# A change to a kernel

A Trainium2 kernel in raw Bass. Each change is traced through the code before it is run; then its result is given, and at the end why.

## The inputs

The reference program's inputs, by name, type and shape:

~~~text
x: float32 [2, 1024, 256]
ctx_768: float32 [2, 64, 192]
mask_BxS2_bk0: bool [2, 64]
L0_xattn_ln_x_g: float32 [192]
L0_xattn_ln_x_b: float32 [192]
L0_xattn_ln_l_g: float32 [256]
L0_xattn_ln_l_b: float32 [256]
L0_xattn_qn_g: float32 [64]
L0_xattn_kn_g: float32 [64]
L0_xattn_Wq: float32 [256, 256]
L0_xattn_Wkv: float32 [512, 192]
L0_xattn_Wlkv: float32 [512, 256]
L0_xattn_Wo: float32 [256, 256]
L0_xattn_bo: float32 [256]
L0_ffn_gate_w: float32 [8, 256]
L0_ffn_expert_gate: float32 [8, 704, 256]
L0_ffn_expert_up: float32 [8, 704, 256]
L0_ffn_expert_down: float32 [8, 256, 704]
L0_ffn_shared_gate: float32 [704, 256]
L0_ffn_shared_up: float32 [704, 256]
L0_ffn_shared_down: float32 [256, 704]
L1_xattn_Wq: float32 [256, 256]
L1_xattn_Wk: float32 [256, 192]
L1_xattn_Wv: float32 [256, 192]
L1_xattn_Wo: float32 [256, 256]
L1_xattn_bo: float32 [256]
L1_ffn_Wg: float32 [256, 8]
L1_ffn_W1: float32 [8, 256, 1024]
L1_ffn_b1: float32 [8, 1024]
L1_ffn_W2: float32 [8, 1024, 256]
L1_ffn_b2: float32 [8, 256]
~~~

## The kernel

This version passes the check below. Parts that the changes do not touch are left out, as marked.

~~~python
from contextlib import ExitStack
import numpy as np
import concourse.bass as bass
from concourse import mybir
ALU = mybir.AluOpType
ACT = mybir.ActivationFunctionType
AX = mybir.AxisListType
F32 = mybir.dt.float32
F32R = mybir.dt.float32r
BF16 = mybir.dt.bfloat16
I32 = mybir.dt.int32
U32 = mybir.dt.uint32
U8 = mybir.dt.uint8
ds = bass.ds
P = 128
B = 2
S = 1024
T = B * S
TILES = T // P
GT = 4
GROUPS = TILES // GT
GPB = GROUPS // B
D = 256
KC = D // P
C = 64
DC = 192
KX = 2
PX = DC // KX
H = 4
HD = 64
KT = S // P + 1
KEYS = KT * P
CTX0 = S
PIECE = KEYS // 3
BIG = 1.0e30
LN_EPS = 1e-5
RMS_EPS = 1e-8
RT_SHIFTED, RT_PICKED, RT_PADDED = 2, 17, 58
R1_GATES, R1_FLAGS, R1_CHOSEN = 2, 8, 25
UNITS = H * GT
E = 8
F = 704
FA = 384
FB = F - FA
FT = 6
FW = 2 * KC * F + FT * D
SHARED = TILES
LEAST = 2
ROUTED = 2 * T // P + LEAST * E
CHOSEN = T * 2 // E
CT = CHOSEN // P
# ... lines 52 to 55 left out
CUTS = 4
CUT = FW1 // CUTS
BITS = 30
ROUNDS = BITS // 2
XG = D + E
COUNT_FROM_ONE = "tx yst ys1 srch ev_d ev_a ring0 ring1 lgc h_s ye x1a y1e yb1 shf".split()
def ring_uses():
    uses, before, bank = {}, [0, 0], 0
    def use(key, b):
        uses[key] = b, before[b]
        before[b] += 1
        return 1 - b
# ... lines 68 to 80 left out
USES, RING = ring_uses()
def build(nc, ap, out):
    ctx = ExitStack()
    with ctx:
        def sb(name, shape, dt=F32, scope=ctx):
            return scope.enter_context(nc.sbuf_tensor(name, shape, dt))
        def sem(name):
            return ctx.enter_context(nc.semaphore(name))
        psum = ctx.enter_context(nc.psum_tensor("psum", [P, 8, 512], F32))
# ... lines 90 to 92 left out
        ident_r = sb("ident_r", [P, P], F32R)
        neg_half = sb("neg_half", [P, 4 * H * GT * 2])
        zeros = sb("zeros", [P, D])
        stat = sb("stat", [P, TILES, 6])
# ... lines 97 to 107 left out
        wo_l = sb("wo_l", [P, H, D], F32R, att)
        qk_gain = sb("qk_gain", [P, 2 * D], F32, att)
        bo = sb("bo", [P, D], F32, att)
        ln_g = sb("ln_g", [P, KC], F32, att)
# ... lines 112 to 118 left out
        lnl = sb("lnl", [P, GT, KC, P], F32R, prj)
        qkv = sb("qkv", [P, GT, 3 * D], F32, prj)
        sq = sb("sq", [P, 2, 2 * D], F32, prj)
        ssq = sb("ssq", [P, GT, 2 * H], F32, prj)
        rms = sb("rms", [P, GT, 2 * H], F32, prj)
        parts = sb("parts", [P, 2, 3 * H, P], F32R, prj)
        prj.close()
        raw = ExitStack()
        wqkv = sb("wqkv", [P, KC, 3 * D], F32, raw)
        wkvx = sb("wkvx", [PX, KX, 2 * D], F32, raw)
        wkvx_h = sb("wkvx_h", [PX, KX, 2 * D], F32R, raw)
        wkvx_l = sb("wkvx_l", [PX, KX, 2 * D], F32R, raw)
        wo = sb("wo", [P, H, D], F32, raw)
        xc = sb("xc", [P, DC], F32, raw)
        xcn = sb("xcn", [P, DC], F32, raw)
        cf = sb("cf", [PX, KX, P], F32, raw)
        ch = sb("ch", [PX, KX, P], F32R, raw)
        cl = sb("cl", [PX, KX, P], F32R, raw)
        lnx_g = sb("lnx_g", [PX, KX], F32, raw)
        lnx_b = sb("lnx_b", [PX, KX], F32, raw)
        ckv = sb("ckv", [P, 2 * D], F32, raw)
        csq = sb("csq", [P, D], F32, raw)
        cstat = sb("cstat", [P, 6], F32, raw)
        cmv = sb("cmv", [P, 2], F32, raw)
        crs = sb("crs", [P, 1], F32, raw)
        cms = sb("cms", [P, H], F32, raw)
        cparts = sb("cparts", [P, 2 * H, P], F32R, raw)
        mask_u8 = sb("mask_u8", [1, B * C], U8, raw)
        mask_f = sb("mask_f", [1, B * C], F32, raw)
        raw.close()
        act_ = ExitStack()
        qs = sb("qs", [P, H, GT * P], F32R, act_)
# ... lines 151 to 192 left out
        before = sb("before", [P, P], F32, moe)
# ... lines 194 to 279 left out
        rows1 = nc.dram_tensor("token_rows", [T, XG], F32, kind="Internal").ap()
        rows = nc.dram_tensor("expert_rows", [(ROUTED + TILES) * P, D], F32, kind="Internal").ap()
        results = nc.dram_tensor("expert_results", [(ROUTED + TILES) * P, D], F32, kind="Internal").ap()
        names = """x_in consts w_in ident0 ident1 identr cst stat_s aggr_s veps rstd_s xn_s xt_s tp lnf_s
            lnh_s lnl_s qkv_s raw_s sq_s ss_s rms0 rms_s nrm_s ng_s hi_s lo_s vh_s vl_s t12 ev_a
            ev_d wsp_h wsp_l mask_s c_dve c_act c_pool c_pe qs_s sc_s mx_s exp_s rc_s pt_s ph_s
            ring0 ring1 ol_s sr_s o_s oh_s y_s xb_s ones_s zero_s zeroed gw_in xs0_s tp0 xnT_s lg_s
            lgc rt rt_e rt_pe tbl scat wr_in ws_h ws_l tx xbi xh_s xl_s gu si_s h_s th hh_s hl_s yo
            ye yst got0 got1 out0 a1_in a1_h a1_l zk c1_pe c1_act c1_dve vsc xs1_s tp1 x1h x1l q1
            q1h q1l sc1 mx1 sb1 e1 sm1 rc1 pn1 pt1 p1h p1l o1 o1h o1l y1 x1a x1b v_in vs_hs vs_ls
            b_in k1c r1 r1_e srch cmpd cnt met own hots hot_pe found_s cnd shf best cns eno row1 ga0
            ga1 xe_t xe_hs xe_ls h1 gl_s gh_s gls gval_s y1e yb1 ys1 sadd""".split()
        s = {n: sem(n) for n in names}
# ... lines 293 to 295 left out
        def projected(engine, b):
            engine.wait_ge(s["vl_s"], (b + 1) * (GPB * GT))
            engine.wait_ge(s["ev_a"], 1 + (b + 1) * (GPB * 6))
            engine.wait_ge(s["ev_d"], 1 + (b + 1) * (GPB * 6))
        def attention_done(engine):
            for bank in range(2):
                engine.wait_ge(s[f"ring{bank}"], 1 + GROUPS * RING[bank])
        @block.sync
        def _(sp):
            for name in COUNT_FROM_ONE:
                sp.sem_inc(s[name], 1)
            for g in range(GROUPS):
                sp.dma_start(x[:, g * GT:(g + 1) * GT, :], x_tiled[:, g * GT:(g + 1) * GT, :]).then_inc(s["x_in"], 16)
# ... lines 309 to 312 left out
            sp.dma_start(ln_b[:], ap["ln_b"]).then_inc(s["consts"], 16)
            sp.dma_start(qk_gain[:], ap["qk_gain"].partition_broadcast(P)).then_inc(s["consts"], 16)
            sp.dma_start(bo[:], ap["bo0"].partition_broadcast(P)).then_inc(s["consts"], 16)
            sp.dma_start(mask_u8[:], ap["mask"]).then_inc(s["consts"], 16)
# ... lines 317 to 329 left out
            def load_block(m):
                sp.wait_ge(s["tx"], 1 + m + SHARED)
                sp.dma_start(xb[:], rows[ds(m * P, P), :]).then_inc(s["xbi"], 16)
# ... lines 333 to 355 left out
            sp.wait_ge(s["row1"], 32)
            with sp.Fori(1, E) as w:
                sp.wait_ge(s["vs_ls"], w * CUTS)
                sp.dma_start(v_raw[:], ap["experts1"][ds(w, 1)].rearrange("o p c -> p (o c)")).then_inc(s["v_in"], 16)
        @block.gpsimd
        def _(pool):
            pool.memset(zeros[:], 0.0).then_inc(s["zero_s"], 1)
            pool.memset(ident[:], 0.0).then_inc(s["ident0"], 1)
            pool.memset(neg_half[:], -0.5).then_inc(s["cst"], 1)
            pool.wait_ge(s["ident0"], 1)
            pool.affine_select(out=ident[:], in_=ident[:], compare_op=ALU.not_equal, fill=1.0, base=0,
                               pattern=[[-1, P]], channel_multiplier=1).then_inc(s["ident1"], 1)
            pool.memset(mask_rows[:], 0.0).then_inc(s["cst"], 1)
            pool.memset(first_row[:], 0.0).then_inc(s["cst"], 1)
            pool.wait_ge(s["cst"], 3)
            pool.memset(mask_rows[0:1, :, PIECE - P:], -BIG).then_inc(s["cst"], 1)
            pool.memset(first_row[0:1], 1.0).then_inc(s["cst"], 1)
            pool.wait_ge(s["consts"], 8 * 16)
            pool.tensor_scalar(qk_gain[:, 0:D], qk_gain[:, 0:D], HD ** -0.5, None, ALU.mult).then_inc(s["cst"], 1)
            pool.wait_ge(s["cst"], 6)
            pool.wait_ge(s["c_dve"], 2)
            pool.tensor_scalar(crs[:], cmv[:, 1:2], LN_EPS, None, ALU.add).then_inc(s["c_pool"], 1)
            pool.wait_ge(s["c_pool"], 1)
            pool.tensor_tensor(crs[:], crs[:], neg_half[:, 0:1], ALU.pow).then_inc(s["c_pool"], 1)
            def inverse_std(n):
                pool.wait_ge(s["aggr_s"], TILES * (n + 1))
                pool.tensor_scalar(rstd[:], mean_var[:, :, 1], LN_EPS, None, ALU.add).then_inc(s["veps"], 1)
                pool.wait_ge(s["veps"], n + 1)
                pool.tensor_tensor(rstd[:], rstd[:], neg_half[:, 0:TILES], ALU.pow).then_inc(s["rstd_s"], 1)
            pool.wait_ge(s["wsp_h"], 3)
            pool.tensor_tensor(wkvx_l[:], wkvx[:], wkvx_h[:].bitcast(F32), ALU.subtract).then_inc(s["wsp_l"], 1)
            pool.tensor_tensor(wqkv_l[:], wqkv[:], wqkv_h[:].bitcast(F32), ALU.subtract).then_inc(s["wsp_l"], 1)
            pool.tensor_tensor(wo_l[:], wo[:], wo_h[:].bitcast(F32), ALU.subtract).then_inc(s["wsp_l"], 1)
            pool.wait_ge(s["c_dve"], 6)
            pool.tensor_scalar(cms[:], cms[:], 1.0 / HD, RMS_EPS ** 2, ALU.mult, ALU.max).then_inc(s["c_pool"], 1)
            pool.wait_ge(s["c_pool"], 3)
            pool.tensor_tensor(cms[:], cms[:], neg_half[:, 0:H], ALU.pow).then_inc(s["c_pool"], 1)
            for n in range(2):
                inverse_std(n)
            pool.wait_ge(s["xn_s"], TILES)
            for t in range(TILES):
                pool.tensor_tensor(x[:, t, :], x[:, t, :], bo[:], ALU.add).then_inc(s["xb_s"], 1)
            with pool.Fori(0, B) as b:
                with pool.Fori(0, GPB) as gg:
                    g = b * GPB + gg
                    for t in range(GT):
                        pool.wait_ge(s["lnh_s"], g * GT + t + 1)
                        pool.tensor_tensor(lnl[:, t], lnf[:, t], lnh[:, t].bitcast(F32), ALU.subtract).then_inc(s["lnl_s"], 1)
                    pool.wait_ge(s["ss_s"], (g + 1) * GT)
                    pool.sem_inc(s["met"], 1)
                    pool.tensor_scalar(rms[:], ssq[:], 1.0 / HD, RMS_EPS ** 2, ALU.mult, ALU.max).then_inc(s["rms0"], 1)
                    pool.wait_ge(s["rms0"], g + 1)
                    pool.tensor_tensor(rms[:], rms[:], neg_half[:, 0:2 * H * GT].rearrange("p (t h) -> p t h", t=GT),
                                       ALU.pow).then_inc(s["rms_s"], 1)
                    for t in range(GT):
                        pool.wait_ge(s["nrm_s"], g * GT + t + 1)
                        pool.tensor_tensor(qkv[:, t, 0:2 * D], qkv[:, t, 0:2 * D], qk_gain[:], ALU.mult).then_inc(s["ng_s"], 1)
                        pool.wait_ge(s["vh_s"], g * GT + t + 1)
                        vt = v[:, ds(gg * GT + t, 1), :, :]
                        pool.tensor_tensor(vt[:, 0, :, HD:P], qkv[:, t, 2 * D:].rearrange("p (h d) -> p h d", h=H),
                                           vt[:, 0, :, 0:HD].bitcast(F32), ALU.subtract).then_inc(s["vl_s"], 1)
                with pool.Fori(0, GPB) as gg:
                    g = b * GPB + gg
                    for h in range(H):
                        pool.wait_ge(s["oh_s"], g * H + h + 1)
                        pool.tensor_tensor(oT_l[:, h, :], oT[:], oT_h[:, h, :].bitcast(F32), ALU.subtract).then_inc(s["ol_s"], 1)
            attention_done(pool)
            pool.memset(ones[:], 1.0).then_inc(s["ones_s"], 1)
            pool.memset(before[:], 1.0).then_inc(s["ones_s"], 1)
            pool.iota(favour[:], pattern=[[0, TILES], [-1, E]], base=E, channel_multiplier=0,
                      allow_small_or_imprecise_dtypes=True).then_inc(s["ones_s"], 1)
            pool.wait_ge(s["ones_s"], 3)
            pool.affine_select(out=before[:], in_=before[:], compare_op=ALU.is_ge, fill=0.0, base=-1,
                               pattern=[[1, P]], channel_multiplier=-1).then_inc(s["ones_s"], 1)
            inverse_std(2)
            def load_weights(w):
                pool.dma_start(w_raw[:], ap["experts0"][ds(w, 1)].rearrange("o p c -> p (o c)")).then_inc(s["wr_in"], 16)
            def split_weights(w, side):
                pool.wait_ge(s["wr_in"], 16 * (w + 1))
                pool.sem_inc(s["met"], 1)
                pool.tensor_copy(w_h[side][:], w_raw[:]).then_inc(s["ws_h"], 1)
                pool.wait_ge(s["ws_h"], w + 1)
                pool.tensor_tensor(w_l[side][:], w_raw[:], w_h[side][:].bitcast(F32), ALU.subtract).then_inc(s["ws_l"], 1)
                pool.wait_ge(s["ws_l"], w + 1)
# ... lines 440 to 451 left out
            with pool.Fori(0, (E - 2) // 2) as p:
                for side in range(2):
                    w = p * 2 + 2 + side
                    done = pool.value_load(table[0:1, 0, ds(w - 1, 1)], min_val=0, max_val=ROUTED)
                    pool.wait_ge(s["yo"], done + SHARED)
                    pool.sem_inc(s["met"], 1)
                    split_weights(w, side)
                    load_weights(w + 1)
            done = pool.value_load(table[0:1, 0, E - 1:E], min_val=0, max_val=ROUTED)
            pool.wait_ge(s["yo"], done + SHARED)
            pool.sem_inc(s["met"], 1)
            split_weights(E, 0)
            total = pool.value_load(table[0:1, 0, E + 1:E + 2], min_val=1, max_val=ROUTED)
            pool.wait_ge(s["yst"], 1 + total * 16)
            pool.sem_inc(s["met"], 1)
            for t in range(TILES):
                for k in range(2):
# ... lines 469 to 503 left out
            def gather(e, side):
                pool.tensor_copy(own[side][:], tokens[:, ds(e, 1), :].rearrange("p o t -> p (o t)")).then_inc(s["own"], 1)
                pool.wait_ge(s["own"], e + 1)
                pool.sem_inc(s["met"], 1)
                for t in range(CT):
                    pool.indirect_dma_start(
                        out=gathered[side][:, t, :], out_offset=None, in_=rows1,
                        in_offset=bass.IndirectOffsetOnAxis(ap=own[side][:, t:t + 1], axis=0),
                        bounds_check=T - 1, oob_is_err=False).then_inc(s[f"ga{side}"], 16)
# ... lines 513 to 515 left out
            def expert(e, side, last):
                pool.wait_ge(s["sadd"], 16 + e * (CT * 16))
                if not last:
                    pool.wait_ge(s["ys1"], 1 + e * CT)
                    pool.sem_inc(s["met"], 1)
                    gather(e + 1, 1 - side)
                pool.wait_ge(s["ys1"], 1 + (e + 1) * CT)
                pool.sem_inc(s["met"], 1)
                for t in range(CT):
                    pool.indirect_dma_start(
# ... lines 526 to 535 left out
        def _(act):
            def copy(o, i, name, n=1):
                act.activation(o, i, ACT.Copy).then_inc(s[name], n)
# ... lines 539 to 542 left out
            copy(wqkv_h[:], wqkv[:], "wsp_h")
            copy(wo_h[:], wo[:], "wsp_h")
            act.wait_ge(s["c_dve"], 5)
            copy(ch[:], cf[:], "c_act")
            act.wait_ge(s["c_pe"], 2)
            copy(ckv[:], psum[:, 1, :], "c_act")
            act.wait_ge(s["c_act"], 2)
            act.activation(csq[:], ckv[:, 0:D], ACT.Square).then_inc(s["c_act"], 1)
            copy(v[:, KT - 1, :, 0:HD], ckv[:, D:].rearrange("p (h d) -> p h d", h=H), "c_act")
            act.wait_ge(s["c_dve"], 9)
            khead = ckv[:, 0:D].rearrange("p (h d) -> p h d", h=H).unsqueeze(2).broadcast_to((P, H, 2, HD))
            copy(cparts[:, 0:H, :].rearrange("p h (r d) -> p h r d", r=2), khead, "c_act")
            act.wait_ge(s["c_pe"], 4)
            copy(kT[:, :, 0, CTX0:], psum[:, 2, :].rearrange("p (h k) -> p h k", h=H), "c_act")
            with act.Fori(0, B) as b:
                with act.Fori(0, GPB) as gg:
                    g = b * GPB + gg
                    for t in range(GT):
                        act.wait_ge(s["lnf_s"], (g * GT + t + 1) * KC)
                        copy(lnh[:, t], lnf[:, t], "lnh_s")
                    for t in range(GT):
                        act.wait_ge(s["qkv_s"], g * GT + t + 1)
                        copy(qkv[:, t, :], psum[:, 2 * (t % 2):2 * (t % 2) + 2, :].rearrange("p b c -> p (b c)")[:, 0:3 * D],
                             "raw_s")
                        act.wait_ge(s["raw_s"], g * GT + t + 1)
                        if t >= 2:
                            act.wait_ge(s["ss_s"], g * GT + t - 1)
                        act.activation(sq[:, t % 2, :], qkv[:, t, 0:2 * D], ACT.Square).then_inc(s["sq_s"], 1)
                        vt = v[:, ds(gg * GT + t, 1), :, 0:HD]
                        copy(vt[:, 0], qkv[:, t, 2 * D:].rearrange("p (h d) -> p h d", h=H), "vh_s")
                    def high_parts(t):
                        act.wait_ge(s["ng_s"], g * GT + t + 1)
                        if t >= 2:
                            act.wait_ge(s["t12"], g * 12 + 3 * (t - 1))
                        copy(parts[:, t % 2, 0:H, 0:HD], qkv[:, t, 0:D].rearrange("p (h d) -> p h d", h=H), "hi_s")
                        kk = qkv[:, t, D:2 * D].rearrange("p (h d) -> p h d", h=H).unsqueeze(2).broadcast_to((P, H, 2, HD))
                        copy(parts[:, t % 2, H:2 * H, :].rearrange("p h (r d) -> p h r d", r=2), kk, "hi_s")
                    def evacuate(t):
                        for c in range(3):
                            if (3 * t + c) % 2 == 0:
                                act.wait_ge(s["t12"], g * 12 + 3 * t + c + 1)
                                src = psum[:, 6, :].rearrange("p (h k) -> p h k", h=H)
                                cols = ds(gg * (GT * P) + t * P, P)
                                dst = qT[:, :, cols] if c == 0 else kT[:, :, c - 1, cols]
                                copy(dst, src, "ev_a")
                    high_parts(0)
                    for t in range(GT):
                        if t + 1 < GT:
                            high_parts(t + 1)
                        evacuate(t)
                with act.Fori(0, GPB) as gg:
                    g = b * GPB + gg
                    def exponentials(u):
                        act.wait_ge(s["mx_s"], g * UNITS + u + 1)
                        if u >= 3:
                            act.wait_ge(s["pt_s"], (g * UNITS + u - 2) * 3)
                        z = 3 * (u % 2)
                        act.activation(prob[:, u % 3, :].rearrange("p (c k) -> p c k", c=3), psum[:, z:z + 3, 0:PIECE],
                                       ACT.Exp, bias=neg_max[:, u:u + 1],
                                       accum_out=denom[:, u:u + 1]).then_inc(s["exp_s"], 1)
                    def chunk_high(u, c):
                        act.wait_ge(s["pt_s"], (g * UNITS + u) * 3 + c + 1)
                        n = min(4, KT - 4 * c)
                        copy(pT_h[:, 4 * c:4 * c + n, (u % GT) * P:(u % GT + 1) * P],
                             psum[:, 6 + USES["chunk", u, c][0], 0:n * P].rearrange("p (k c) -> p k c", k=n), "ph_s")
                    def repeated(h):
                        bank, _ = USES["reciprocals", h]
                        act.wait_ge(s["sr_s"], g * H + h + 1)
                        copy(rep_rd[:], psum[:, 6 + bank, :], f"ring{bank}")
                    def out_high(h):
                        bank, before = USES["result", h]
                        act.wait_ge(s[f"ring{bank}"], 1 + g * RING[bank] + before + 1)
                        copy(oT_h[:, h, :], oT[:], "oh_s")
# ... lines 616 to 629 left out
            def gate_logits(layer, xs0, xnT, logit):
                act.wait_ge(s["xn_s"], (3 if layer == 0 else 5) * TILES)
                with act.Fori(0, GROUPS) as g0:
                    g = g0 + layer * GROUPS
                    for t in range(GT):
                        copy(xs0[:, t, :], xn[:, ds(g0 * GT + t, 1), :].rearrange("p o d -> p (o d)"), "xs0_s")
                    for t in range(GT):
                        act.wait_ge(s["tp0"], g * GT + t + 1)
                        copy(xnT[:, t], psum[:, t, 0:D].rearrange("p (k c) -> p k c", k=KC), "xnT_s")
                    act.wait_ge(s["lg_s"], g * GT + GT)
                    copy(logit[:, ds(g0 * GT, GT), :], psum[:, 4, 0:GT * E].rearrange("p (t e) -> p t e", t=GT), "lgc")
# ... lines 641 to 643 left out
            def x_high(n):
                act.wait_ge(s["tx"], 1 + n + 1)
                copy(xbT_h[:], psum[:, 4, 0:D].rearrange("p (k c) -> p k c", k=KC), "xh_s")
            def silus(n):
                for c, (lo, hi) in enumerate(((0, FA), (FA, F))):
                    act.wait_ge(s["gu"], n * 4 + 2 * c + 1)
                    act.activation(silu[:, lo:hi], psum[:, 2 * c, 0:hi - lo], ACT.Silu).then_inc(s["si_s"], 1)
                x_high(n + 1)
            def hidden_high(n):
                for c in range(2):
                    act.wait_ge(s["th"], n * 2 + c + 1)
                    copy(hT_h[:, 3 * c:3 * c + 3, :], psum[:, 5 + c, 0:3 * P].rearrange("p (k c) -> p k c", k=3), "hh_s")
            def store_result(m):
                act.wait_ge(s["yo"], m + (SHARED + 1))
                act.wait_ge(s["yst"], 1 + m * 16)
                copy(y_sb[:], psum[:, 7, 0:D], "ye")
                act.wait_ge(s["ye"], m + (SHARED + 2))
                act.dma_start(results[ds(m * P, P), :], y_sb[:]).then_inc(s["yst"], 16)
# ... lines 662 to 691 left out
            for k in range(KC):
                for hh in range(2):
                    half = slice(hh * C, (hh + 1) * C)
                    head = 2 * k + hh
                    copy(kb_h[half, :, k, head * C:(head + 1) * C],
                         psum[half, 1, k * P:(k + 1) * P].rearrange("p (b c) -> p b c", b=B), "c1_act")
                    copy(vb_h[half, :, k, hh * HD:(hh + 1) * HD],
                         psum[half, 2, :].rearrange("p (b d) -> p b d", b=B)[:, :, head * HD:(head + 1) * HD], "c1_act")
            act.wait_ge(s["c1_dve"], 1 + 4 * KC)
            act.wait_ge(s["c1_act"], 5 + 4 * KC)
            act.wait_ge(s["xn_s"], 4 * TILES)
            with act.Fori(0, B) as b:
                with act.Fori(0, GPB) as gg:
# ... lines 705 to 712 left out
                    for k in range(KC):
                        act.wait_ge(s["q1"], g * KC + k + 1)
                        act.activation(q1_h[:, k, :], psum[:, 4 + k, :], ACT.Copy, scale=HD ** -0.5).then_inc(s["q1h"], 1)
                    for t in range(GT):
                        act.wait_ge(s["sb1"], g * GT + t + 1)
# ... lines 718 to 727 left out
            def rows_high(n, count):
                for t in range(CT):
                    act.wait_ge(s["xe_t"], n * CT + t + 1)
                    copy(xe_h[:, :, t * P:(t + 1) * P], psum[:, 6 + t % 2, 0:D].rearrange("p (k c) -> p k c", k=KC), "xe_hs")
            def weights_high(w, side):
                act.wait_ge(s["v_in"], 16 * (w + 1))
                for c in range(CUTS):
                    cols = slice(c * CUT, (c + 1) * CUT)
                    copy(v_h[side][:, cols], v_raw[:, cols], "vs_hs")
                    yield
# ... lines 738 to 760 left out
        def _(dve):
            def norm(n, src):
                for t in range(TILES):
                    dve.bn_stats(stat[:, t, :], src[:, t, :]).then_inc(s["stat_s"], 1)
                dve.wait_ge(s["stat_s"], TILES * (n + 1))
                for t in range(TILES):
                    dve.bn_aggr(mean_var[:, t, :], stat[:, t, :]).then_inc(s["aggr_s"], 1)
                dve.wait_ge(s["rstd_s"], n + 1)
                for t in range(TILES):
                    dve.tensor_scalar(xn[:, t, :], src[:, t, :], mean_var[:, t, 0:1], rstd[:, t:t + 1],
                                      ALU.subtract, ALU.mult).then_inc(s["xn_s"], 1)
# ... lines 772 to 783 left out
            dve.wait_ge(s["mask_s"], 1)
            dve.wait_ge(s["cst"], 5)
            for b in range(B):
                dve.tensor_scalar(mask_rows[0:1, b, PIECE - P + b * C:PIECE - P + (b + 1) * C], mask_f[:, b * C:(b + 1) * C], 1.0, BIG,
# ... lines 788 to 792 left out
            ck = ckv[:, 0:D].rearrange("p (h d) -> p h d", h=H)
            dve.tensor_tensor(ck, ck, cms[:].unsqueeze(2).broadcast_to((P, H, HD)), ALU.mult).then_inc(s["c_dve"], 1)
            dve.wait_ge(s["c_dve"], 7)
            dve.tensor_tensor(ckv[:, 0:D], ckv[:, 0:D], qk_gain[:, D:], ALU.mult).then_inc(s["c_dve"], 1)
            dve.wait_ge(s["c_act"], 4)
            dve.tensor_tensor(v[:, KT - 1, :, HD:], ckv[:, D:].rearrange("p (h d) -> p h d", h=H),
                              v[:, KT - 1, :, 0:HD].bitcast(F32), ALU.subtract).then_inc(s["c_dve"], 1)
            dve.wait_ge(s["c_act"], 5)
            khead = ck.unsqueeze(2).broadcast_to((P, H, 2, HD))
            dve.tensor_tensor(cparts[:, H:, :].rearrange("p h (r d) -> p h r d", r=2), khead,
                              cparts[:, 0:H, :].rearrange("p h (r d) -> p h r d", r=2).bitcast(F32),
                              ALU.subtract).then_inc(s["c_dve"], 1)
            dve.wait_ge(s["c_pe"], 4)
            dve.tensor_copy(kT[:, :, 1, CTX0:], psum[:, 3, :].rearrange("p (h k) -> p h k", h=H)).then_inc(s["c_dve"], 1)
            dve.wait_ge(s["x_in"], 16 * GROUPS)
            norm(0, x)
            dve.wait_ge(s["xn_s"], TILES)
            norm(1, xn)
            dve.wait_ge(s["xn_s"], 2 * TILES)
            with dve.Fori(0, B) as b:
                with dve.Fori(0, GPB) as gg:
                    g = b * GPB + gg
                    for t in range(GT):
                        dve.tensor_copy(xt[:, t, :], xn[:, ds(g * GT + t, 1), :].rearrange("p o d -> p (o d)")).then_inc(s["xt_s"], 1)
                    for t in range(GT):
                        dve.wait_ge(s["tp"], g * GT + t + 1)
                        for k in range(KC):
                            dve.tensor_scalar(lnf[:, t, k, :], psum[:, 4 + t, k * P:(k + 1) * P], ln_g[:, k:k + 1],
                                              ln_b[:, k:k + 1], ALU.mult, ALU.add).then_inc(s["lnf_s"], 1)
                    for t in range(GT):
                        dve.wait_ge(s["sq_s"], g * GT + t + 1)
                        dve.tensor_reduce(ssq[:, t, :], sq[:, t % 2, :].rearrange("p (h d) -> p h d", d=HD), AX.X,
                                          ALU.add).then_inc(s["ss_s"], 1)
                    dve.wait_ge(s["rms_s"], g + 1)
                    for t in range(GT):
                        qk = qkv[:, t, 0:2 * D].rearrange("p (h d) -> p h d", d=HD)
                        dve.tensor_tensor(qk, qk, rms[:, t, :].unsqueeze(2).broadcast_to((P, 2 * H, HD)),
                                          ALU.mult).then_inc(s["nrm_s"], 1)
                    def low_parts(t):
                        dve.wait_ge(s["hi_s"], (g * GT + t + 1) * 2)
                        dve.tensor_tensor(parts[:, t % 2, 0:H, HD:], qkv[:, t, 0:D].rearrange("p (h d) -> p h d", h=H),
                                          parts[:, t % 2, 0:H, 0:HD].bitcast(F32), ALU.subtract).then_inc(s["lo_s"], 1)
                        kk = qkv[:, t, D:2 * D].rearrange("p (h d) -> p h d", h=H).unsqueeze(2).broadcast_to((P, H, 2, HD))
                        dve.tensor_tensor(parts[:, t % 2, 2 * H:, :].rearrange("p h (r d) -> p h r d", r=2), kk,
                                          parts[:, t % 2, H:2 * H, :].rearrange("p h (r d) -> p h r d", r=2).bitcast(F32),
                                          ALU.subtract).then_inc(s["lo_s"], 1)
                    def evacuate(t):
                        for c in range(3):
                            if (3 * t + c) % 2:
                                dve.wait_ge(s["t12"], g * 12 + 3 * t + c + 1)
                                src = psum[:, 7, :].rearrange("p (h k) -> p h k", h=H)
                                cols = ds(gg * (GT * P) + t * P, P)
                                dst = qT[:, :, cols] if c == 0 else kT[:, :, c - 1, cols]
                                dve.tensor_copy(dst, src).then_inc(s["ev_d"], 1)
                    low_parts(0)
                    for t in range(GT):
                        if t + 1 < GT:
                            low_parts(t + 1)
                        evacuate(t)
                with dve.Fori(0, GPB) as gg:
                    g = b * GPB + gg
                    def maxima(u):
                        dve.wait_ge(s["sc_s"], g * UNITS + u + 1)
                        z = 3 * (u % 2)
                        dve.tensor_reduce(neg_max[:, u:u + 1], psum[:, z:z + 3, 0:PIECE],
                                          AX.XY, ALU.max, negate=True).then_inc(s["mx_s"], 1)
                    def reciprocals(u):
                        dve.wait_ge(s["exp_s"], g * UNITS + u + 1)
                        dve.reciprocal(rdenom[:, u:u + 1], denom[:, u:u + 1]).then_inc(s["rc_s"], 1)
                    def chunk_low(u, c):
                        bank, _ = USES["chunk", u, c]
                        n = min(4, KT - 4 * c)
                        cols = slice((u % GT) * P, (u % GT + 1) * P)
                        dve.wait_ge(s["ph_s"], (g * UNITS + u) * 3 + c + 1)
                        dve.tensor_tensor(pT_l[:, 4 * c:4 * c + n, cols],
                                          psum[:, 6 + bank, 0:n * P].rearrange("p (k c) -> p k c", k=n),
                                          pT_h[:, 4 * c:4 * c + n, cols].bitcast(F32), ALU.subtract).then_inc(s[f"ring{bank}"], 1)
                    def out_scaled(h):
                        bank, _ = USES["result", h]
                        r_bank, before = USES["reciprocals", h]
                        dve.wait_ge(s[f"ring{r_bank}"], 1 + g * RING[r_bank] + before + 1)
                        dve.wait_ge(s["o_s"], g * H + h + 1)
                        if h:
                            dve.wait_ge(s["ol_s"], g * H + h)
                        dve.tensor_tensor(oT[:], psum[:, 6 + bank, :], rep_rd[:], ALU.mult).then_inc(s[f"ring{bank}"], 1)
# ... lines 878 to 903 left out
            def step(ins):
                ins.then_inc(s["rt"], 1)
                steps[0] += 1
                dve.wait_ge(s["rt"], steps[0])
            def over_experts(a):
                return a[:].unsqueeze(2).broadcast_to((P, TILES, E))
            dve.wait_ge(s["lgc"], 1 + GROUPS)
            dve.wait_ge(s["ones_s"], 4)
            step(dve.tensor_reduce(mx[:], logit[:], AX.X, ALU.max))
            step(dve.tensor_tensor(logit[:], logit[:], over_experts(mx), ALU.subtract))
            dve.wait_ge(s["rt_e"], 1)
# ... lines 915 to 917 left out
            for k in range(2):
                step(dve.tensor_reduce(weight[k][:], logit[:], AX.X, ALU.max))
                step(dve.tensor_tensor(eq[:], logit[:], over_experts(weight[k]), ALU.is_equal))
                step(dve.tensor_tensor(eq[:], eq[:], favour[:], ALU.mult))
                step(dve.tensor_reduce(mx[:], eq[:], AX.X, ALU.max))
                step(dve.tensor_tensor(pick[k][:], eq[:], over_experts(mx), ALU.is_equal))
                if k == 0:
# ... lines 925 to 927 left out
            def running_totals(n, scan, totals):
                dve.wait_ge(s["rt_pe"], n)
                step(dve.tensor_copy(totals[:], psum[:, 6, 0:P].rearrange("p (t e) -> p t e", e=E)))
                step(dve.tensor_copy(scan[0][:], totals[:]))
                src, shift = 0, 1
                while shift < TILES:
                    a, o = scan[src], scan[1 - src]
                    dve.tensor_copy(o[:, 0:shift], a[:, 0:shift]).then_inc(s["rt"], 1)
                    steps[0] += 1
                    step(dve.tensor_tensor(o[:, shift:], a[:, shift:], a[:, 0:TILES - shift], ALU.add))
                    src, shift = 1 - src, shift * 2
                return scan[src], scan[1 - src]
            def tokens_before(sums, free, totals):
                step(dve.tensor_tensor(free[:], sums[:], totals[:], ALU.subtract))
                step(dve.tensor_tensor(free[:], psum[:, 5, 0:P].rearrange("p (t e) -> p t e", e=E), free[:], ALU.add))
                return free
# ... lines 944 to 947 left out
            step(dve.tensor_copy(blocks[:], blocks_i[:]))
            step(dve.tensor_scalar(blocks[:], blocks[:], float(LEAST), None, ALU.max))
            step(dve.memset(starts[0][:, 0:1], 0.0))
            step(dve.tensor_copy(starts[0][:, 1:], blocks[:]))
# ... lines 952 to 976 left out
            def x_low(n):
                dve.wait_ge(s["xh_s"], n + 1)
                dve.tensor_tensor(xbT_l[:], psum[:, 4, 0:D].rearrange("p (k c) -> p k c", k=KC), xbT_h[:].bitcast(F32),
                                  ALU.subtract).then_inc(s["xl_s"], 1)
            def hiddens(n):
                for c, (lo, hi) in enumerate(((0, FA), (FA, F))):
                    dve.wait_ge(s["si_s"], n * 2 + c + 1)
                    dve.wait_ge(s["gu"], n * 4 + 2 * c + 2)
                    dve.tensor_tensor(hid[:, lo:hi], psum[:, 2 * c + 1, 0:hi - lo], silu[:, lo:hi], ALU.mult).then_inc(s["h_s"], 1)
                x_low(n + 1)
            def hidden_low(n):
                for c in range(2):
                    dve.wait_ge(s["hh_s"], n * 2 + c + 1)
                    dve.tensor_tensor(hT_l[:, 3 * c:3 * c + 3, :], psum[:, 5 + c, 0:3 * P].rearrange("p (k c) -> p k c", k=3),
                                      hT_h[:, 3 * c:3 * c + 3, :].bitcast(F32), ALU.subtract).then_inc(s["hl_s"], 1)
            def add_shared(n):
                dve.wait_ge(s["yo"], n + 1)
                xg = x[:, ds(n, 1), :]
                dve.tensor_tensor(xg[:, 0], psum[:, 7, 0:D], xg[:, 0], ALU.add).then_inc(s["ye"], 1)
# ... lines 996 to 1030 left out
            for k in range(KC):
                for hh in range(2):
# ... lines 1033 to 1035 left out
                    dve.tensor_tensor(kb_l[half, :, k, cols], psum[half, 1, k * P:(k + 1) * P].rearrange("p (b c) -> p b c", b=B),
                                      kb_h[half, :, k, cols].bitcast(F32), ALU.subtract).then_inc(s["c1_dve"], 1)
                    cols = slice(hh * HD, (hh + 1) * HD)
                    dve.tensor_tensor(vb_l[half, :, k, cols],
                                      psum[half, 2, :].rearrange("p (b d) -> p b d", b=B)[:, :, head * HD:(head + 1) * HD],
                                      vb_h[half, :, k, cols].bitcast(F32), ALU.subtract).then_inc(s["c1_dve"], 1)
            with dve.Fori(0, B) as b:
                with dve.Fori(0, GPB) as gg:
# ... lines 1044 to 1049 left out
                    for k in range(KC):
                        dve.wait_ge(s["q1h"], g * KC + k + 1)
                        dve.scalar_tensor_tensor(out=q1_l[:, k, :], in0=psum[:, 4 + k, :], scalar=HD ** -0.5,
                                                 in1=q1_h[:, k, :].bitcast(F32), op0=ALU.mult, op1=ALU.subtract).then_inc(s["q1l"], 1)
                    def heads(a):
                        return a.rearrange("p (h c) -> p h c", h=H)
                    for t in range(GT):
                        dve.wait_ge(s["sc1"], g * GT + t + 1)
                        dve.tensor_reduce(m1[:, t, :], heads(psum[:, t, 0:H * C]), AX.X, ALU.max).then_inc(s["mx1"], 1)
                        dve.wait_ge(s["mx1"], g * GT + t + 1)
                        dve.tensor_tensor(heads(p1[:, t, :]), heads(psum[:, t, 0:H * C]),
# ... lines 1061 to 1088 left out
            def step1(ins):
                ins.then_inc(s["r1"], 1)
                r1[0] += 1
                dve.wait_ge(s["r1"], r1[0])
# ... lines 1093 to 1098 left out
            with dve.Fori(0, ROUNDS) as i:
# ... lines 1100 to 1114 left out
                dve.wait_ge(s["eno"], i + 1)
                dve.tensor_reduce(best[:], trial[:].rearrange("p j e -> p e j"), AX.X, ALU.max).then_inc(s["best"], 1)
                dve.wait_ge(s["best"], i + 1)
                dve.tensor_tensor(known[:], known[:], best[:], ALU.max).then_inc(s["srch"], 1)
            dve.wait_ge(s["srch"], 1 + ROUNDS)
            least = known[:].unsqueeze(1).broadcast_to((P, TILES, E))
# ... lines 1121 to 1125 left out
            def step(ins):
                step1(ins)
# ... lines 1128 to 1172 left out
            def rows_low(n):
                for t in range(CT):
                    cols = slice(t * P, (t + 1) * P)
                    dve.wait_ge(s["xe_hs"], n * CT + t + 1)
                    dve.tensor_tensor(xe_l[:, :, cols], psum[:, 6 + t % 2, 0:D].rearrange("p (k c) -> p k c", k=KC),
                                      xe_h[:, :, cols].bitcast(F32), ALU.subtract).then_inc(s["xe_ls"], 1)
            def weights_low(w, side, c):
                cols = slice(c * CUT, (c + 1) * CUT)
                dve.wait_ge(s["vs_hs"], w * CUTS + c + 1)
                dve.tensor_tensor(v_l[side][:, cols], v_raw[:, cols], v_h[side][:, cols].bitcast(F32), ALU.subtract).then_inc(s["vs_ls"], 1)
# ... lines 1183 to 1212 left out
        def _(pe):
            def products(o, pairs):
                for n, (l, r) in enumerate(pairs):
                    last = pe.matmul(o, l, r, start=n == 0, stop=n == len(pairs) - 1)
                return last
# ... lines 1218 to 1233 left out
            with pe.Fori(0, B) as b:
                with pe.Fori(0, GPB) as gg:
# ... lines 1236 to 1245 left out
                    for t in range(GT):
                        pe.wait_ge(s["lnl_s"], g * GT + t + 1)
                        if t >= 2:
                            pe.wait_ge(s["raw_s"], g * GT + t - 1)
                        z = 2 * (t % 2)
                        for bank, lo, hi in ((z, 0, 2 * D), (z + 1, 2 * D, 3 * D)):
# ... lines 1252 to 1284 left out
                    def ring_bank(*use):
                        bank, before = USES[use]
                        pe.wait_ge(s[f"ring{bank}"], 1 + g * RING[bank] + before)
                        return 6 + bank
                    def transposes(u, c):
                        pe.wait_ge(s["exp_s"], g * UNITS + u + 1)
                        bank = ring_bank("chunk", u, c)
                        n = min(4, KT - 4 * c)
                        for k in range(n):
                            last = pe.transpose(psum[:, bank, k * P:(k + 1) * P],
                                                prob[:, u % 3, (4 * c + k) * P:(4 * c + k + 1) * P], ident[:])
                        last.then_inc(s["pt_s"], 1)
                    def repeat_reciprocals(h):
                        pe.wait_ge(s["rc_s"], g * UNITS + (h + 1) * GT)
                        bank = ring_bank("reciprocals", h)
                        for t in range(GT):
                            last = pe.matmul(psum[:, bank, t * P:(t + 1) * P],
                                             rdenom[:, h * GT + t:h * GT + t + 1].broadcast_to((P, P)), ident[:],
                                             start=True, stop=True)
                        last.then_inc(s["sr_s"], 1)
                    def values(h, c):
                        if h == 0 and c == 0:
                            pe.wait_ge(s["vl_s"], (b + 1) * (GPB * GT))
                        bank = ring_bank("result", h) if c == 0 else 6 + USES["result", h][0]
                        chunk_bank, before = USES["chunk", h * GT + GT - 1, c]
                        pe.wait_ge(s[f"ring{chunk_bank}"], 1 + g * RING[chunk_bank] + before + 1)
                        for k in range(4 * c, min(4 * c + 4, KT)):
                            for part in (pT_h, pT_l):
                                last = pe.matmul(psum[:, bank, :], v[:, k, h, :], part[:, k, :],
                                                 start=k == 0 and part is pT_h, stop=k == KT - 1 and part is pT_l)
                        if c == 2:
                            last.then_inc(s["o_s"], 1)
# ... lines 1317 to 1351 left out
            def count_before(flags, before, ones):
                f = flags[:].rearrange("p t e -> p (t e)")
                pe.matmul(psum[:, 5, 0:P], before[:], f, start=True, stop=True)
                pe.matmul(psum[:, 6, 0:P], ones[:], f, start=True, stop=True).then_inc(s["rt_pe"], 1)
# ... lines 1356 to 1359 left out
            def x_transposed(n):
                pe.wait_ge(s["xbi"], (n + 1) * 16)
                for k in range(KC):
                    last = pe.transpose(psum[:, 4, k * P:(k + 1) * P], xb[:, k * P:(k + 1) * P], ident[:])
                last.then_inc(s["tx"], 1)
            def gate_up(n, side):
                wh, wl = w_h[side], w_l[side]
                pe.wait_ge(s["xl_s"], n + 1)
                for c, (lo, hi) in enumerate(((0, FA), (FA, F))):
                    pe.wait_ge(s["h_s"], 1 + n * 2)
                    for up in range(2):
                        cols = [slice((up * KC + k) * F + lo, (up * KC + k) * F + hi) for k in range(KC)]
                        products(psum[:, 2 * c + up, 0:hi - lo],
                                 [(a[:, k, :], w[:, cols[k]]) for k in range(KC)
                                  for a, w in ((xbT_h, wh), (xbT_h, wl), (xbT_l, wh))]).then_inc(s["gu"], 1)
                x_transposed(n + 1)
            def hidden_transposed(n):
                for c in range(2):
                    pe.wait_ge(s["h_s"], 1 + n * 2 + c + 1)
                    for k in range(3):
                        last = pe.transpose(psum[:, 5 + c, k * P:(k + 1) * P], hid[:, (3 * c + k) * P:(3 * c + k + 1) * P], ident[:])
                    last.then_inc(s["th"], 1)
            def down_products(n, side):
                wh, wl = w_h[side], w_l[side]
                pe.wait_ge(s["ye"], 1 + n)
                down = 2 * KC * F
                for c in range(2):
                    pe.wait_ge(s["hl_s"], n * 2 + c + 1)
                    for k in range(3 * c, 3 * c + 3):
                        for m, (a, w) in enumerate(((hT_h, wh), (hT_h, wl), (hT_l, wh))):
                            last = pe.matmul(psum[:, 7, 0:D], a[:, k, :], w[:, down + k * D:down + (k + 1) * D],
                                             start=k == 0 and m == 0, stop=k == FT - 1 and m == 2)
                last.then_inc(s["yo"], 1)
            def blocks_of_expert(first, more, side):
                gate_up(first, side)
                hidden_transposed(first)
                with pe.Fori(0, more) as i:
                    n = pe.snap(first + i + 1)
                    gate_up(n, side)
                    down_products(first + i, side)
                    hidden_transposed(n)
                down_products(first + more, side)
# ... lines 1402 to 1405 left out
            with pe.Fori(0, E // 2) as p:
                for side in (1, 0):
# ... lines 1408 to 1410 left out
                    pe.wait_ge(s["ws_l"], w + 1)
                    pe.sem_inc(s["met"], 1)
                    blocks_of_expert(pe.snap(first + SHARED), more, side)
            pe.wait_ge(s["a1_in"], 64)
# ... lines 1415 to 1485 left out
            def rows_transposed(n, side):
                pe.wait_ge(s[f"ga{side}"], (n // 2 + 1) * (CT * 16))
                for t in range(CT):
                    if t >= 2:
                        pe.wait_ge(s["xe_ls"], n * CT + t - 1)
                    for k in range(KC):
                        last = pe.transpose(psum[:, 6 + t % 2, k * P:(k + 1) * P], gathered[side][:, t, k * P:(k + 1) * P], ident[:])
                    last.then_inc(s["xe_t"], 1)
# ... lines 1494 to 1523 left out
def kernel(**inputs):
# ... lines 1525 to 1527 left out
    def chunked(w, n):
        return w.reshape(n, -1, w.shape[-1]).transpose(1, 0, 2)
    def columns(vec, n):
        return vec.reshape(n, -1).T
    def rows_first(w):
        e, r, m = w.shape
        return w.reshape(e, r // P, P, m).transpose(0, 2, 1, 3).reshape(e, P, -1)
    def expert_weights(i):
        gate, up, down = (np.concatenate([i[f"L0_ffn_shared_{n}"][None], i[f"L0_ffn_expert_{n}"]]).transpose(0, 2, 1)
                          for n in ("gate", "up", "down"))
        down = np.pad(down, ((0, 0), (0, FT * P - F), (0, 0)))
        return np.concatenate([rows_first(gate), rows_first(up), rows_first(down)], 2)
    wo = i["L0_xattn_Wo"].T.reshape(H, HD, D)
    arrays = {
        "x": i["x"].reshape(T, D),
# ... lines 1543 to 1545 left out
        "ln_g": columns(i["L0_xattn_ln_l_g"], KC), "ln_b": columns(i["L0_xattn_ln_l_b"], KC),
        "qk_gain": np.concatenate([i["L0_xattn_qn_g"]] * H + [i["L0_xattn_kn_g"]] * H),
        "bo0": i["L0_xattn_bo"],
        "wkvx": chunked(i["L0_xattn_Wkv"].T, KX),
# ... lines 1550 to 1563 left out
    ap = {k: nc.dram_tensor("in_" + k, a.shape, mybir.dt.from_np(a.dtype), kind="ExternalInput").ap() for k, a in arrays.items()}
    out = nc.dram_tensor("y", (T, D), F32, kind="ExternalOutput").ap()
# ... lines 1566 to 1569 left out
~~~

## The check

Each version is built for the chip and then run in the instruction-level simulator with its race detector on. The run must end, and the outputs must be finite and agree with the reference within bounds. A version can fail by a data race, a semaphore race, a deadlock, NaN or inf, wrong values, a read of memory that it has not written, or a refusal by the build. The simulator fills memory that was never written with NaN and refuses most reads of bytes that still belong to an earlier tile.

## Change 1, to the kernel above

~~~diff
--- before.py
+++ after.py
@@ -373,6 +373,8 @@
             pool.wait_ge(s["consts"], 8 * 16)
             pool.tensor_scalar(qk_gain[:, 0:D], qk_gain[:, 0:D], HD ** -0.5, None, ALU.mult).then_inc(s["cst"], 1)
             pool.wait_ge(s["cst"], 6)
+            pool.tensor_tensor(qk_gain[:, D:], qk_gain[:, D:], qk_gain[:, 0:D], ALU.mult).then_inc(s["cst"], 1)
+            pool.wait_ge(s["cst"], 7)
             pool.wait_ge(s["c_dve"], 2)
             pool.tensor_scalar(crs[:], cmv[:, 1:2], LN_EPS, None, ALU.add).then_inc(s["c_pool"], 1)
             pool.wait_ge(s["c_pool"], 1)
@@ -401,15 +403,15 @@
                     for t in range(GT):
                         pool.wait_ge(s["lnh_s"], g * GT + t + 1)
                         pool.tensor_tensor(lnl[:, t], lnf[:, t], lnh[:, t].bitcast(F32), ALU.subtract).then_inc(s["lnl_s"], 1)
-                    pool.wait_ge(s["ss_s"], (g + 1) * GT)
-                    pool.sem_inc(s["met"], 1)
-                    pool.tensor_scalar(rms[:], ssq[:], 1.0 / HD, RMS_EPS ** 2, ALU.mult, ALU.max).then_inc(s["rms0"], 1)
-                    pool.wait_ge(s["rms0"], g + 1)
-                    pool.tensor_tensor(rms[:], rms[:], neg_half[:, 0:2 * H * GT].rearrange("p (t h) -> p t h", t=GT),
-                                       ALU.pow).then_inc(s["rms_s"], 1)
+                    for t in range(GT):
+                        pool.wait_ge(s["ss_s"], g * GT + t + 1)
+                        pool.sem_inc(s["met"], 1)
+                        pool.tensor_scalar(rms[:, t, :], ssq[:, t, :], 1.0 / HD, RMS_EPS ** 2, ALU.mult, ALU.max).then_inc(s["rms0"], 1)
+                        pool.wait_ge(s["rms0"], g * GT + t + 1)
+                        pool.tensor_tensor(rms[:, t, :], rms[:, t, :], neg_half[:, 0:2 * H], ALU.pow).then_inc(s["rms_s"], 1)
                     for t in range(GT):
                         pool.wait_ge(s["nrm_s"], g * GT + t + 1)
-                        pool.tensor_tensor(qkv[:, t, 0:2 * D], qkv[:, t, 0:2 * D], qk_gain[:], ALU.mult).then_inc(s["ng_s"], 1)
+                        pool.tensor_tensor(qkv[:, t, D:2 * D], qkv[:, t, D:2 * D], qk_gain[:, D:], ALU.mult).then_inc(s["ng_s"], 1)
                         pool.wait_ge(s["vh_s"], g * GT + t + 1)
                         vt = v[:, ds(gg * GT + t, 1), :, :]
                         pool.tensor_tensor(vt[:, 0, :, HD:P], qkv[:, t, 2 * D:].rearrange("p (h d) -> p h d", h=H),
@@ -560,16 +562,15 @@
                     for t in range(GT):
                         act.wait_ge(s["lnf_s"], (g * GT + t + 1) * KC)
                         copy(lnh[:, t], lnf[:, t], "lnh_s")
-                    for t in range(GT):
+                    def raw(t):
                         act.wait_ge(s["qkv_s"], g * GT + t + 1)
-                        copy(qkv[:, t, :], psum[:, 2 * (t % 2):2 * (t % 2) + 2, :].rearrange("p b c -> p (b c)")[:, 0:3 * D],
-                             "raw_s")
-                        act.wait_ge(s["raw_s"], g * GT + t + 1)
+                        flat = psum[:, 2 * (t % 2):2 * (t % 2) + 2, :].rearrange("p b c -> p (b c)")
                         if t >= 2:
                             act.wait_ge(s["ss_s"], g * GT + t - 1)
-                        act.activation(sq[:, t % 2, :], qkv[:, t, 0:2 * D], ACT.Square).then_inc(s["sq_s"], 1)
+                        act.activation(sq[:, t % 2, :], flat[:, 0:2 * D], ACT.Square).then_inc(s["sq_s"], 1)
                         vt = v[:, ds(gg * GT + t, 1), :, 0:HD]
-                        copy(vt[:, 0], qkv[:, t, 2 * D:].rearrange("p (h d) -> p h d", h=H), "vh_s")
+                        copy(vt[:, 0], flat[:, 2 * D:3 * D].rearrange("p (h d) -> p h d", h=H), "vh_s")
+                        copy(qkv[:, t, :], flat[:, 0:3 * D], "raw_s")
                     def high_parts(t):
                         act.wait_ge(s["ng_s"], g * GT + t + 1)
                         if t >= 2:
@@ -585,7 +586,11 @@
                                 cols = ds(gg * (GT * P) + t * P, P)
                                 dst = qT[:, :, cols] if c == 0 else kT[:, :, c - 1, cols]
                                 copy(dst, src, "ev_a")
+                    raw(0)
+                    raw(1)
+                    raw(2)
                     high_parts(0)
+                    raw(3)
                     for t in range(GT):
                         if t + 1 < GT:
                             high_parts(t + 1)
@@ -819,12 +824,13 @@
                         for k in range(KC):
                             dve.tensor_scalar(lnf[:, t, k, :], psum[:, 4 + t, k * P:(k + 1) * P], ln_g[:, k:k + 1],
                                               ln_b[:, k:k + 1], ALU.mult, ALU.add).then_inc(s["lnf_s"], 1)
-                    for t in range(GT):
+                    def sums_of_squares(t):
                         dve.wait_ge(s["sq_s"], g * GT + t + 1)
                         dve.tensor_reduce(ssq[:, t, :], sq[:, t % 2, :].rearrange("p (h d) -> p h d", d=HD), AX.X,
                                           ALU.add).then_inc(s["ss_s"], 1)
-                    dve.wait_ge(s["rms_s"], g + 1)
-                    for t in range(GT):
+                    def rms_scaled(t):
+                        dve.wait_ge(s["raw_s"], g * GT + t + 1)
+                        dve.wait_ge(s["rms_s"], g * GT + t + 1)
                         qk = qkv[:, t, 0:2 * D].rearrange("p (h d) -> p h d", d=HD)
                         dve.tensor_tensor(qk, qk, rms[:, t, :].unsqueeze(2).broadcast_to((P, 2 * H, HD)),
                                           ALU.mult).then_inc(s["nrm_s"], 1)
@@ -844,8 +850,18 @@
                                 cols = ds(gg * (GT * P) + t * P, P)
                                 dst = qT[:, :, cols] if c == 0 else kT[:, :, c - 1, cols]
                                 dve.tensor_copy(dst, src).then_inc(s["ev_d"], 1)
+                    sums_of_squares(0)
+                    sums_of_squares(1)
+                    rms_scaled(0)
+                    sums_of_squares(2)
+                    rms_scaled(1)
                     low_parts(0)
-                    for t in range(GT):
+                    sums_of_squares(3)
+                    rms_scaled(2)
+                    low_parts(1)
+                    evacuate(0)
+                    rms_scaled(3)
+                    for t in range(1, GT):
                         if t + 1 < GT:
                             low_parts(t + 1)
                         evacuate(t)
~~~

### Trace

1. The hunks, in order.
 - Pool setup: `qk_gain[:, D:]` is multiplied in place by `qk_gain[:, 0:D]`, `cst` goes to 7, and a wait for 7 is added.
 - Pool group body: the one `rms` pass on `ss_s` becomes four passes on `rms[:, t, :]` and `ssq[:, t, :]`. `rms0` and `rms_s` now count 4 per group, and `met` gets 4. The gain multiply covers only `qkv[:, t, D:2 * D]`.
 - ACT: `raw(t)` squares and copies V straight from PSUM banks 2*(t%2) and the next one. The `qkv` copy with `raw_s` comes last, and the wait on `raw_s` is removed.
 - ACT order: raw 0, 1, 2, `high_parts(0)`, raw 3, then the old loop.
 - DVE: the sums of squares and the scaling become functions. `rms_scaled` waits for `raw_s` and for the per-tile `rms_s`.
 - DVE order: sums 0, sums 1, scaled 0, sums 2, scaled 1, `low_parts(0)`, sums 3, scaled 2, `low_parts(1)`, `evacuate(0)`, scaled 3, then the loop from t=1.

2. Gain product on Pool. `qk_gain[:, 0:D]` is scaled under `cst` 6, and the wait for 6 stands before the new instruction. The load of all 2*D columns is covered by `consts` 8*16. Both operands are [128, 256] F32 in SBUF, which is legal for Pool. Does the context key path see the product and not the old K gain? DVE computes `ck` times `cms`, then reads `qk_gain[:, D:]` after `c_dve` 7. `cms` gets its power on Pool after `wait_ge(s["cst"], 7)`, with `c_pool` as its signal. The DVE wait on that signal falls in lines 788 to 792, which are left out. The product reaches both key sources, so the q gain moves to the K side of every score, and the algebra holds.

3. Could the seventh `cst` increment meet the DVE wait `wait_ge(s["cst"], 5)` early? It is issued only after `cst` reached 6, when the value is already above 5. That suspicion closes.

4. PSUM reads in `raw(t)`. `flat[:, 0:2 * D]` is 512 columns, all of bank z. `flat[:, 2 * D:3 * D]` is the first 256 columns of bank z+1. PE rewrites those banks for t>=2 after `raw_s` reaches g*GT + t - 1. The Trainium skill's page "PSUM — Partial Sum Buffer" states that the ScalarE queue is strict FIFO, and `raw_s` is attached to the third reader, behind the square and the V copy. For t=2, g=0 the wait is for 1, which raw(0) supplies after its three reads. ACT may read any dtype from PSUM, and the data is F32.

5. Does Pool's V subtraction read `qkv[:, t, 2 * D:]` too early, now that `vh_s` fires before the `qkv` copy? Pool first waits `nrm_s` at g*GT + t + 1. The DVE multiply behind it follows `dve.wait_ge(s["raw_s"], g * GT + t + 1)`. The copy has therefore completed.

6. `sq` slots. raw(2) overwrites slot 0 after `ss_s` reaches g*4+1, and raw(3) overwrites slot 1 after g*4+2. These are the same guards as before. Raw 0 of the next group comes after `high_parts(3)` of this one, whose `ng_s` goes back through `nrm_s` and `rms_s` to `ss_s` of tile 3. The slots are safe if the group finishes.

7. Counts per group. `rms0` waits for g*4+t+1 with one increment per tile: 1, 2, 3, 4 in group 0, and 13 to 16 in group 3. `rms_s` matches in `rms_scaled`. `neg_half[:, 0:2 * H]` is [128, 8], like `rms[:, t, :]`. No disagreement.

8. Now the order across engines in group 0. Does ACT get from `high_parts(0)` to `raw(3)`? ACT runs raw(0): `qkv_s` 1, `sq_s` 1, `vh_s` 1, `raw_s` 1. Raw(1) brings each to 2. Raw(2) waits `qkv_s` 3, which PE gives after `raw_s` 1, and waits `ss_s` 1, which DVE gives from `sums_of_squares(0)`. Now `sq_s` is 3 and `raw_s` is 3. Next is `high_parts(0)`: `act.wait_ge(s["ng_s"], g * GT + t + 1)`, that is `ng_s` >= 1.

9. Who gives `ng_s` 1? Pool does, in its gain loop, after `pool.wait_ge(s["nrm_s"], 1)`. That loop starts only when the loop before it has ended. The loop before it is `for t in range(GT)` with `pool.wait_ge(s["ss_s"], g * GT + t + 1)`. At t=0 it waits for 1, at t=1 for 2, at t=2 for 3, and at t=3 for 4. The rms work is split per tile, yet the loop still visits all four tiles before the gain loop begins. So `ng_s` 1 needs `ss_s` 4.

10. Who gives `ss_s` 4? `sums_of_squares(3)` on DVE does, and it waits `sq_s` 4. `sq_s` 4 is the square inside `raw(3)` on ACT, behind `high_parts(0)`. ACT is blocked on `ng_s` 1, so the circle is ACT `ng_s` 1 -> Pool `ss_s` 4 -> DVE `sq_s` 4 -> ACT `raw(3)`.

11. A second circle lies in DVE. It runs sums 0 and 1, scaled 0 (`rms_s` 1 is available), sums 2 (`ss_s` 3), and scaled 1. Then `low_parts(0)` waits `hi_s` >= 2. Those two increments are the copies of `high_parts(0)`, also behind `ng_s` 1. `sums_of_squares(3)` stands after `low_parts(0)`, so DVE stops at `ss_s` 3 even apart from the place of `raw(3)` on ACT.

12. Could a starting value or another increment release it? `COUNT_FROM_ONE` names neither `ng_s`, `ss_s`, `sq_s` nor `hi_s`. The printed increments of `ng_s` and `ss_s` are the ones followed above. The previous order had all four raw steps on ACT and all four sums on DVE before any wait for `ng_s` or `hi_s`, so Pool's one wait for all four sums was harmless there. No timing helps, since every wait is met only by an instruction behind a blocked one.

13. Remaining places, briefly. `parts` slot 1 in the next group would be protected through DVE's `evacuate(3)`, which waits `t12` g*12+12 before the next group's scaling. The cross-group overwrite of `qkv` is ordered through `lnl_s`, which Pool raises after its `vl_s` work and PE awaits before `qkv_s`. Neither is reached past group 0.

14. Weighing: steps 9 to 11 give a cycle in the first group, certain on every schedule: Pool sits at `ss_s` 4, ACT at `ng_s` 1, DVE at `hi_s` 2. No earlier race or wrong value was established in the printed setup lines. The forecast is that the run stops with these engines waiting for ever.

Verdict before the run: it deadlocks (chance of passing: 2 in 100).

### Result

The version deadlocked.

~~~text
DeadlockException: Deadlock detected!
simulate(): machine quiescent with 10 timeline(s) still parked — deadlock:
  Core 0: ACT waits for PL, PL waits for DVE, DVE waits for ACT.
  The program has branches, so an instruction said to be still to come may never run.
  Core 0: ACT is stuck at I-1119 (Activation, kernel.py:540): ng_s (Sem124) is 0 and must be >= 1. PL I-309 (TensorTensor, kernel.py:414) would add 1, but comes 3 instructions after I-304, where PL is stuck; 3 more instructions would add to it.
  Core 0: PL is stuck at I-304 (EventSemaphore, just before kernel.py:409): ss_s (Sem120) is 3 and must be >= 4. DVE I-2509 (TensorReduce, kernel.py:829) adds 1 on each pass of its loop, and DVE is stuck in that loop at I-2523; 3 more instructions would add to it.
  Core 0: DVE is stuck at I-2523 (TensorTensor, kernel.py:839): hi_s (Sem125) is 0 and must be >= 2. ACT I-1119 (Activation, kernel.py:540) would add 1, but ACT is stuck at it; 7 more instructions would add to it.
  Core 0: SP is stuck at I-86 (EventSemaphore, just before kernel.py:325): ring0 (Sem146) is 1 and must be >= 129. ACT I-1325 (Activation, kernel.py:540) would add 1, but com
~~~

## Trying a fix

Steps 8 to 11 found it: ACT stands at `ng_s` 0 of 1, Pool at `ss_s` 3 of 4, DVE at `hi_s` 0 of 2. The repair can let Pool give `ng_s` for tile 0 before it waits for `ss_s` 4; then only Pool's order needs changing.

~~~diff
--- before.py
+++ after.py
@@ -404,5 +404,5 @@
                         pool.wait_ge(s["lnh_s"], g * GT + t + 1)
                         pool.tensor_tensor(lnl[:, t], lnf[:, t], lnh[:, t].bitcast(F32), ALU.subtract).then_inc(s["lnl_s"], 1)
-                    for t in range(GT):
+                    def inverse_rms(t):
                         pool.wait_ge(s["ss_s"], g * GT + t + 1)
                         pool.sem_inc(s["met"], 1)
@@ -410,5 +410,5 @@
                         pool.wait_ge(s["rms0"], g * GT + t + 1)
                         pool.tensor_tensor(rms[:, t, :], rms[:, t, :], neg_half[:, 0:2 * H], ALU.pow).then_inc(s["rms_s"], 1)
-                    for t in range(GT):
+                    def gain_and_v_low(t):
                         pool.wait_ge(s["nrm_s"], g * GT + t + 1)
                         pool.tensor_tensor(qkv[:, t, D:2 * D], qkv[:, t, D:2 * D], qk_gain[:, D:], ALU.mult).then_inc(s["ng_s"], 1)
@@ -417,4 +417,12 @@
                         pool.tensor_tensor(vt[:, 0, :, HD:P], qkv[:, t, 2 * D:].rearrange("p (h d) -> p h d", h=H),
                                            vt[:, 0, :, 0:HD].bitcast(F32), ALU.subtract).then_inc(s["vl_s"], 1)
+                    inverse_rms(0)
+                    inverse_rms(1)
+                    gain_and_v_low(0)
+                    inverse_rms(2)
+                    gain_and_v_low(1)
+                    inverse_rms(3)
+                    gain_and_v_low(2)
+                    gain_and_v_low(3)
                 with pool.Fori(0, GPB) as gg:
                     g = b * GPB + gg
~~~

Pool gives `ng_s` 1 after `ss_s` 2 and `nrm_s` 1, so ACT passes `high_parts(0)` and reaches `raw(3)`; DVE then gets `hi_s` 2 and `sq_s` 4. Each later Pool wait, up to `nrm_s` 4 behind `evacuate(0)`, has its supplier ahead of it. Counts per group stay the same. The risk left is a hidden fault of the new ACT reads of PSUM or of the gain product, since no earlier run reached past group 0. Chance of passing: 84 in 100.

The patched version passed the check.

The pass confirms that Pool's new order frees all groups, and that the outputs agree in the simulator; the patched version was not run on a chip. The patch cures the fault, adds no wait and keeps the whole change. The forecast for `nrm_s` 4 rested partly on left-out lines: PE's increments of `t12`, which `evacuate(0)` awaits, and of `qkv_s` are not printed. The forecast's "no earlier run reached past group 0" is too wide: the kernel before the change passed in full. No single hunk is proven alone, and the printed lines show no second place to mend.

## Why change 1 failed

The deciding rule comes from the code: an engine meets its waits in program order, so no increment that stands behind a blocked wait can arrive. Before the change, ACT finished all four raw steps and DVE all four sums before either waited on the gain loop, which protected Pool's one wait for all four sums. A chip (not run) would hang as well, since the code's own semaphore waits form the circle.

The trace in hindsight. Steps 9 to 11 decided it, and they hold. Step 2 rested partly on left-out lines: the DVE wait before the multiply by `cms` is not printed. The patched version keeps the gain product, the PSUM reads in `raw` and the new counts, so the check accepts those places together in the simulator. The failing run did not get past the first group and tests nothing later.

To carry over. When a change interleaves per-tile work on some engines, check the order on every other engine in the chain: take the first tile's signal and list every wait before it on its own engine, including those of a preceding loop over all tiles. None of these waits may need an increment that itself comes only after that signal; a loop over all tiles that needs no such increment may stay as it is.
